# A change to a kernel

A Trainium2 kernel in raw Bass. Each change is traced through the code before it is run; then its result is given, and at the end why.

## The reference

~~~python
import numpy as np
import jax
import jax.numpy as jnp
def _softmax(x, axis=-1):
    return jax.nn.softmax(x, axis=axis)
def _gelu(x):
    return jax.nn.gelu(x, approximate=True)
def _silu(x):
    return jax.nn.silu(x)
def _sigmoid(x):
    return jax.nn.sigmoid(x)
def _layernorm(x, axis=-1, eps=1e-05):
    m = jnp.mean(x, axis=axis, keepdims=True)
    v = jnp.var(x, axis=axis, keepdims=True)
    return (x - m) / jnp.sqrt(v + eps)
def _scatter_add(tgt, idx, src, axis=0):
    return tgt.at[idx].add(src)
def _segment_sum(src, seg, n):
    return jax.ops.segment_sum(src, seg, n)
kernel_name = 'mk_gnn_resnorm_d1_gnn_r8_6c7342'
def setup_inputs(seed: int=0):
    np.random.seed(seed)
    _w = jnp.asarray
    def _rec_inputs():
        import jax
        import jax.numpy as jnp
        _gk = jax.random.key(seed)
        x = -0.0005121 + 1.001 * jax.random.normal(jax.random.fold_in(_gk, 1), (12500, 64), jnp.float32)
        _s = jax.random.randint(jax.random.fold_in(_gk, 2), (100000,), 0, 12500, jnp.int32)
        _d = jax.random.randint(jax.random.fold_in(_gk, 3), (100000,), 0, 12500, jnp.int32)
        _loop = jnp.arange(12500, dtype=jnp.int32)
        src = jnp.concatenate([_s, _d, _loop])
        dst = jnp.concatenate([_d, _s, _loop])
        _o = jnp.argsort(dst, stable=True)
        src = src[_o]
        dst = dst[_o]
        edge_attr_32 = 0.000216709 + 1.00012 * jax.random.normal(jax.random.fold_in(_gk, 12), (212500, 32), jnp.float32)
        return (x, src, dst, edge_attr_32)
    x, src, dst, edge_attr_32 = _rec_inputs()
    def _L0_gnn_setup():
        import jax, jax.numpy as jnp
        import numpy as np
        N_NODES = 6250
        N_EDGES = 100000
        D_NODE = 64
        D_EDGE = 32
        D_HID = 128
        def _mlp(x, W1, b1, W2, b2):
            return jax.nn.relu(x @ W1 + b1) @ W2 + b2
        key = jax.random.key(seed)
        ks = jax.random.split(key, 12)
        inp = {'nodes': jax.random.normal(ks[0], (N_NODES, D_NODE), dtype=jnp.float32), 'row': jax.random.randint(ks[1], (N_EDGES,), 0, N_NODES, dtype=jnp.int32), 'col': jax.random.randint(ks[2], (N_EDGES,), 0, N_NODES, dtype=jnp.int32), 'edge_features': jax.random.normal(ks[3], (N_EDGES, D_EDGE), dtype=jnp.float32)}
        d_in_msg = 2 * D_NODE + D_EDGE
        inp['mW1'] = jax.random.normal(ks[4], (d_in_msg, D_HID), dtype=jnp.float32) / np.sqrt(d_in_msg)
        inp['mb1'] = jnp.zeros((D_HID,), dtype=jnp.float32)
        inp['mW2'] = jax.random.normal(ks[5], (D_HID, D_NODE), dtype=jnp.float32) / np.sqrt(D_HID)
        inp['mb2'] = jnp.zeros((D_NODE,), dtype=jnp.float32)
        d_in_upd = 2 * D_NODE
        inp['uW1'] = jax.random.normal(ks[6], (d_in_upd, D_HID), dtype=jnp.float32) / np.sqrt(d_in_upd)
        inp['ub1'] = jnp.zeros((D_HID,), dtype=jnp.float32)
        inp['uW2'] = jax.random.normal(ks[7], (D_HID, D_NODE), dtype=jnp.float32) / np.sqrt(D_HID)
        inp['ub2'] = jnp.zeros((D_NODE,), dtype=jnp.float32)
        return inp
    _L0_gnn_all = _L0_gnn_setup()
    _L0_gnn_in = {k: v for k, v in _L0_gnn_all.items() if k in ('mW1', 'mb1', 'mW2', 'mb2', 'uW1', 'ub1', 'uW2', 'ub2')}
    del _L0_gnn_all
    return {'x': x, 'src': src, 'dst': dst, 'edge_attr_32': edge_attr_32, 'L0_gnn_mW1': _L0_gnn_in['mW1'], 'L0_gnn_mb1': _L0_gnn_in['mb1'], 'L0_gnn_mW2': _L0_gnn_in['mW2'], 'L0_gnn_mb2': _L0_gnn_in['mb2'], 'L0_gnn_uW1': _L0_gnn_in['uW1'], 'L0_gnn_ub1': _L0_gnn_in['ub1'], 'L0_gnn_uW2': _L0_gnn_in['uW2'], 'L0_gnn_ub2': _L0_gnn_in['ub2']}
def reference(x, src, dst, edge_attr_32, L0_gnn_mW1, L0_gnn_mb1, L0_gnn_mW2, L0_gnn_mb2, L0_gnn_uW1, L0_gnn_ub1, L0_gnn_uW2, L0_gnn_ub2):
    import jax
    import jax.numpy as jnp
    def _L0_gnn_ref(nodes, row, col, edge_features, mW1, mb1, mW2, mb2, uW1, ub1, uW2, ub2):
        import jax, jax.numpy as jnp
        import numpy as np
        N_NODES = 6250
        N_EDGES = 100000
        D_NODE = 64
        D_EDGE = 32
        D_HID = 128
        def _mlp(x, W1, b1, W2, b2):
            return jax.nn.relu(x @ W1 + b1) @ W2 + b2
        msg_in = jnp.concatenate([nodes[row], nodes[col], edge_features], axis=-1)
        messages = _mlp(msg_in, mW1, mb1, mW2, mb2)
        aggregated = jax.ops.segment_sum(messages, col, num_segments=nodes.shape[0])
        upd_in = jnp.concatenate([nodes, aggregated], axis=-1)
        return _mlp(upd_in, uW1, ub1, uW2, ub2)
    x = _layernorm(x + _L0_gnn_ref(x, src, dst, edge_attr_32, L0_gnn_mW1, L0_gnn_mb1, L0_gnn_mW2, L0_gnn_mb2, L0_gnn_uW1, L0_gnn_ub1, L0_gnn_uW2, L0_gnn_ub2), axis=-1)
    return x
_drawn_inputs = setup_inputs
def setup_inputs(seed=0):
    import zlib
    import numpy as np
    out = dict(_drawn_inputs(seed))
    spreads = {'L0_gnn_mb1': (0.0, 0.1),
     'L0_gnn_mb2': (0.0, 0.1),
     'L0_gnn_ub1': (0.0, 0.437),
     'L0_gnn_ub2': (0.0, 0.358)}
    factors = {}
    for name, (base, spread) in spreads.items():
        noise = np.random.default_rng([zlib.crc32(name.encode()), seed]).standard_normal(out[name].shape)
        drawn = base * np.exp(spread * noise) if base else spread * noise
        out[name] = jnp.asarray(drawn.astype(out[name].dtype))
    for name, factor in factors.items():
        out[name] = (out[name] * factor).astype(out[name].dtype)
    return out
~~~

## The kernel

This version passes the check below. Parts that the changes do not touch are left out, as marked.

~~~python
from contextlib import ExitStack
from itertools import count as count_up
import concourse.bass as bass
from concourse import mybir
F32 = mybir.dt.float32
I32 = mybir.dt.int32
ALU = mybir.AluOpType
ACT = mybir.ActivationFunctionType
AX_X = mybir.AxisListType.X
P = 128
N, E = 12500, 212500
D, DE, H = 64, 32, 128
EPS = 1e-5
TILES = 4
GE = TILES * P
PT = 2 * TILES
PW = PT * P
NG = -(-E // GE)
PAIRS = -(-E // PW)
SLOTS = 4
ITERS = PAIRS // SLOTS
LAST_PAIR = PAIRS - 1
LAST_COUNT = E - LAST_PAIR * PW
TAIL = LAST_COUNT - GE
ET = -(-E // P)
WIN = P - DE
WMAX = N - WIN
NC = 256
NP = NC // 2
CHUNKS = N // NC
LAST = (N - CHUNKS * NC) // 2
LAG = 6
ENDS = CHUNKS + 1 - (ITERS - LAG)
NEAR_END = PAIRS - 3
XC = PT * P
XN = N // XC
XLAST = (N - XN * XC) // 4
XL = 2
TABLE = [(q, P if q < XN else XLAST) for q in range(XN + 1)]
RAW = 6
FIRST = RAW + 1
PREP = 3
DFIRST = 6 * SLOTS
SI, SR = LAST_PAIR // 3, 3
ZEROS_ACT = (1, 3)
ZEROS_DVE = (0, 2, 4, 5, 6)
Q_FITS = 7
Q_WEIGHTS = 8
Q_DST = 4
Q_PAIRS = 8
X_AFTER = {0: 3, 1: 4, 3: 5, 5: 6}
CLEAR = 4096
ONES = 100
UPD, Y, SQUARES, SCALE, STORE, PUT = 0, 1, 2, 3, 4, 5
STAGES = ((UPD,), (Y,), (SQUARES,), (SCALE, PUT))
EARLY = 16
COL_FROM = 13
COL_TILE = PT - 1
COL_ACT = 64
COL_LOAD = 16
COL_DVE = 24
COL_ROWS = 8
AHEAD = 2 * SLOTS
COL_GROUP = 3
LAST_ROWS = TILES - 1
LAST_TILES = ((LAST_ROWS, P), (TILES, TAIL))
GR = H + 1
SUM_ROWS = -(-(N + P) // P) * P
assert RAW + SLOTS < COL_FROM <= EARLY and EARLY % AHEAD == 0
assert SLOTS < RAW < 2 * SLOTS and sorted(ZEROS_ACT + ZEROS_DVE) == list(range(-(-(XN + 1) // XL)))
assert PAIRS == SLOTS * ITERS == SI * SR + 1 and 0 < TAIL < P and LAST <= NP == P and len(STAGES) == SLOTS
assert N == 2 * (CHUNKS * NP + LAST) and N == 4 * (XN * 2 * P + XLAST) and ENDS == 3
def gnn_kernel(nc, x, xT, srcT, dst, dstT, edgeT, mW1, mb1, mW2T, mb2, uW1, ub1, uW2, ub2, out):
    table_src = nc.dram_tensor("table_src", (N, H), F32, kind="Internal").ap()
    table_dst = nc.dram_tensor("table_dst", (N, H), F32, kind="Internal").ap()
    sums_d = nc.dram_tensor("sums_d", (SUM_ROWS, GR), F32, kind="Internal").ap()
    with ExitStack() as ctx:
        def sb(name, shape, dt=F32):
            return ctx.enter_context(nc.sbuf_tensor(name, shape, dt))
        def pb(name, shape):
            return ctx.enter_context(nc.psum_tensor(name, shape, F32))
        def sem(name):
            return ctx.enter_context(nc.semaphore(name))
        agg = sb("agg", [P, N])
        xdeg = sb("xdeg", [P, N])
        dst_rel = sb("dst_rel", [P, NG * TILES])
        start_b = sb("start_b", [P, PAIRS])
        start_i = sb("start_i", [1, PAIRS], I32)
        idx_all = sb("idx_all", [P, EARLY * PT], I32)
        idx = sb("idx", [P, AHEAD, PT], I32)
        raw_x = sb("raw_x", [P, RAW - SLOTS, PT, D])
        raw_t = sb("raw_t", [P, PW])
        gath = sb("gath", [P, SLOTS, PW])
# ... lines 94 to 98 left out
        deg = sb("deg", [P, SLOTS])
        place = sb("place", [P, PAIRS])
        lane = sb("lane", [P, 1])
        col_src = sb("col_src", [1, SLOTS, P], I32)
        col_x = sb("col_x", [D, SLOTS, P])
        root = sb("root", [P, 1])
        ident = sb("ident", [P, P])
# ... lines 106 to 149 left out
        g_col_b = lhs[:, 0, GE:GE + P]
        g_spare, g_dcol, g_again, g_to = (deg[:, i:i + 1] for i in range(4))
        mb1b = onehot[:, 0, 0:H]
        g_isrc, g_idst, g_iout = (idx[:, 0, i:i + 1] for i in range(3))
        ps_pre = [pb(f"ps_pre{i}", [P, PW]) for i in range(2)]
        ps_sum = [pb(f"ps_sum{i}", [P, GE]) for i in range(2)]
        ps_node = pb("ps_node", [P, GE])
# ... lines 157 to 183 left out
        xdeg_zero_dve = sem("xdeg_zero_dve")
        idx_first_in = sem("idx_first_in")
        idx_rest_in = sem("idx_rest_in")
        idx_in = [sem(f"idx_in{i}") for i in range(AHEAD)]
        raw_got = [sem(f"raw_got{i}") for i in range(RAW)]
        raw_zero = sem("raw_zero")
        raw_turned = sem("raw_turned")
# ... lines 191 to 195 left out
        first_wins = sem("first_wins")
        pe_steps = sem("pe_steps")
        rhs_made = sem("rhs_made")
        col_src_in = [sem(f"col_src_in{i}") for i in range(SLOTS)]
        cols_act = sem("cols_act")
        cols_dve = sem("cols_dve")
        col_zero = sem("col_zero")
        gath_zero = sem("gath_zero")
        rows_in = [sem(f"rows_in{i}") for i in range(SLOTS)]
        gathered = [sem(f"gathered{i}") for i in range(SLOTS)]
# ... lines 206 to 208 left out
        hsum_made = sem("hsum_made")
# ... lines 210 to 243 left out
        def after(eng, s, value):
            if not isinstance(value, int) or value > 0:
                eng.wait_ge(s, value)
        def let(eng):
            eng.sem_inc(passed, 1)
        def cols(start, count):
            return slice(start, start + count) if isinstance(start, int) else bass.ds(start, count)
        def pair(it, k, back=0):
            it, k = it + (k - back) // SLOTS, (k - back) % SLOTS
            p = it * SLOTS + k
            return None if isinstance(p, int) and not 0 <= p < PAIRS else (p, it, k)
        def is_last(p):
            return isinstance(p, int) and p == LAST_PAIR
        def hot(k, j, m):
            return onehot[0:m, k, j * WIN:(j + 1) * WIN]
        def win(p, k):
            at = 2 * P + (p // 2 * P if isinstance(p, int) and p < PREP else 0)
            return ps_sum[(k + 1) % 2][0:WIN, at:at + P]
        def parts(p):
            return ((0, TILES, P), (TILES, 1, TAIL)) if is_last(p) else ((0, PT, P),)
        def tiles_of(p):
            return [(first + j, m) for first, t, m in parts(p) for j in range(t)]
        def rows_of(p):
            return LAST_ROWS if is_last(p) else PT
        def count_of(p):
            return LAST_COUNT if is_last(p) else PW
        def steps_for_pre(p):
            return 0 if isinstance(p, int) and p < 0 else p + 2 if is_raw(p) else p
        def steps_for_sum(p):
            return 0 if isinstance(p, int) and p < 0 else p + 3
        def steps_for_window(p):
            return p - 2
        def pairs(eng, step, node, tail):
            for it in range(ITERS - 1):
                for k in range(SLOTS):
                    step(it, k)
                    if it >= LAG:
                        for stage in STAGES[k]:
                            node(it - LAG, stage, NP)
            def end(i, stage):
                c = ITERS - LAG + i
                node(c, stage, NP if c < CHUNKS else LAST, i)
            for k in range(SLOTS):
                step(ITERS - 1, k)
                for stage in STAGES[k]:
                    node(ITERS - 1 - LAG, stage, NP)
            end(0, UPD)
            tail(0)
            tail(1)
            end(0, Y)
            end(1, UPD)
            tail(2)
            end(0, SQUARES)
            end(1, Y)
            tail(3)
            end(2, UPD)
            end(0, SCALE)
            end(0, PUT)
            end(1, SQUARES)
            end(2, Y)
            end(1, SCALE)
            end(1, PUT)
            end(2, SQUARES)
            end(2, SCALE)
            end(2, PUT)
        def is_raw(p):
            return isinstance(p, int) and p < RAW
        def raw(r, j):
            return hid[:, r, j * D:(j + 1) * D] if r < SLOTS else raw_x[:, r - SLOTS, j, :]
        def has_cols(p):
            return COL_FROM <= p < PAIRS
        def col_tile(p):
            return LAST_ROWS if is_last(p) else COL_TILE
        def gathers_of(p):
            return rows_of(p) if is_last(p) else PT - has_cols(p)
        def got(p):
            return 16 * sum(gathers_of(q) for q in range(RAW, p + 1) if q % SLOTS == p % SLOTS)
        def col_loads(p):
            return 16 * sum(has_cols(q) for q in range(COL_FROM, p + 1) if q % SLOTS == p % SLOTS)
        def col_batches(p):
            return sum(has_cols(q) for q in range(COL_FROM, p + 1))
        def col_before(p):
            return next((q for q in range(p - SLOTS, COL_FROM - 1, -SLOTS) if has_cols(q)), None)
        def has_rows(p):
            return COL_FROM <= p < LAST_PAIR
        def rows_got(p):
            return 16 * COL_ROWS * sum(has_rows(q) for q in range(p % SLOTS, p + 1, SLOTS))
        col_regs = count_up()
        def load_regs(eng, k, start, count):
            regs = [eng.alloc_register(f"col{next(col_regs)}") for n in range(count)]
            for n in range(0, count, 32):
                eng.load(regs[n:n + 32], col_src[0:1, k, start + n:start + min(n + 32, count)])
            return regs
        def copy_batch(eng, copy, k, start, regs):
            for n in range(0, len(regs), COL_GROUP):
                of = []
                for reg in regs[n:n + COL_GROUP]:
                    src = eng.snap(reg, donate=True, min_val=0, max_val=N - 1)
                    of.append(xdeg[0:D, bass.ds(src, 1)])
                for col in of:
                    eng.lower_ap(col)
                for j, col in enumerate(of):
                    ins = copy(col_x[:, k, start + n + j:start + n + j + 1], col)
            return ins
        def wait_cols(eng, p):
            k = p % SLOTS
            eng.wait_ge(col_src_in[k], col_loads(p))
            if col_before(p) is not None:
                eng.wait_ge(pe_steps, steps_for_pre(col_before(p)))
            let(eng)
        def p_early(p):
            return p < EARLY
        def src_by_tile(p, k, j, m):
            ap = idx_all[0:m, p * PT + j:p * PT + j + 1] if p_early(p) else idx[0:m, p % AHEAD, j:j + 1]
            return bass.IndirectOffsetOnAxis(ap=ap, axis=0)
        HALVES = (slice(0, DFIRST * PT), slice(DFIRST * PT, NG * TILES))
        def free(c, slot):
            return c - slot if isinstance(c, int) else c
        def all_nodes(eng, node, looped=True):
            for c in range(1 if looped else CHUNKS):
                for k in range(UPD, STORE + 1):
# ... lines 365 to 371 left out
        def tiles(eng, tile):
            tile(0, P)
            with eng.Fori(1, ET - 1) as t:
                tile(t, P)
            tile(ET - 1, E - (ET - 1) * P)
        def blocks(eng, part):
            part(0, P)
            with eng.Fori(1, N // P) as b:
                part(b, P)
            part(N // P, N % P)
        def stored(eng, phase):
            for k in range(SLOTS):
                eng.wait_ge(rows_stored[phase][k], 16 * sum(q % SLOTS == k for q, _ in TABLE))
        def load_x(eng, i):
            at = slice(i * XL * XC, min((i + 1) * XL * XC, N))
            eng.dma_start(xdeg[0:D, at], xT[:, at]).then_inc(x_in[i], 16)
# ... lines 388 to 397 left out
        def _(sp):
            def load_dst(half):
                at = HALVES[half]
                sp.dma_start(dst_i[:, at], dstT[:, at]).then_inc(dst_in[half], 16)
            def load_pair(p, it, k):
                count = count_of(p)
                after(sp, pe_steps, steps_for_pre(p - SLOTS))
                sp.dma_start(lhs[WIN:P, k, 0:count], edgeT[:, cols(p * PW, count)]).then_inc(edge_in[k], 16)
                here = dst[cols(p * PW, count)].rearrange("(a n) -> a n", a=1)
                sp.dma_start(dst_t[0:WIN, k, 0:count], here.broadcast_to([WIN, count])).then_inc(dst_b_in[k], 16)
            def load_idx(p):
                if p >= EARLY + AHEAD:
                    sp.wait_ge(hsum_made, p - AHEAD + 1)
                sp.dma_start(idx[:, p % AHEAD, :], srcT[:, cols(p * PT, PT)]).then_inc(idx_in[p % AHEAD], 16)
            win_regs = []
            def load_window(p, it, k):
                if isinstance(p, int) and SLOTS <= p < SLOTS + PREP:
                    sp.wait_ge(first_wins, 1)
                elif not (isinstance(p, int) and p < SLOTS):
                    sp.wait_ge(pe_steps, steps_for_window(p - SLOTS))
                if p < SLOTS:
                    start = sp.value_load(start_i[0:1, cols(p, 1)], min_val=0, max_val=WMAX)
                else:
                    if k == 0:
                        regs = [sp.alloc_register(f"start{p + i}") for i in range(SLOTS)]
                        sp.load(regs, start_i[0:1, p:p + SLOTS])
                        win_regs.extend(regs)
                    start = sp.snap(win_regs.pop(0), donate=True, min_val=0, max_val=WMAX)
                sp.dma_start(xwin[0:D, k, :], xT[:, bass.ds(start, WIN)]).then_inc(win_in[k], 16)
# ... lines 427 to 434 left out
            for q, m in TABLE:
# ... lines 436 to 440 left out
                if q == Q_PAIRS:
                    sp.wait_ge(starts_ready, 1)
                    for p in range(PREP):
                        load_pair(p, 0, p)
                        load_window(p, 0, p)
                    load_window(PREP, 0, PREP)
                    sp.dma_start(idx_all[:, FIRST * PT:], srcT[:, FIRST * PT:EARLY * PT]).then_inc(idx_rest_in, 16)
            sp.wait_ge(fits_ready, 1)
            fit = sp.value_load(fits[0:1, 0:1], min_val=0, max_val=1)
            def step(it, k):
                if isinstance(it, int) and (it, k) == (0, 1):
                    load_dst(1)
                if pair(it, k, -SLOTS):
                    load_window(*pair(it, k, -SLOTS))
                if pair(it, k, -PREP):
                    load_pair(*pair(it, k, -PREP))
                p = it * SLOTS + k
                if has_cols(p + SLOTS):
                    load_cols(p + SLOTS, col_tile(p + SLOTS), P)
                if p + SLOTS == PAIRS:
                    load_cols(p + SLOTS, TILES, TAIL)
                if EARLY <= p + AHEAD - 1 < PAIRS:
                    load_idx(p + AHEAD - 1)
                if has_rows(p + PREP):
                    load_rows(p + PREP, (k + PREP) % SLOTS)
            def load_cols(p, tile, count):
                if has_cols(p - SLOTS):
                    sp.wait_ge(cols_act, col_batches(p - SLOTS))
                    sp.wait_ge(cols_dve, 2 * col_batches(p - SLOTS))
                of = srcT[0:count, cols(min(p, LAST_PAIR) * PT + tile, 1)].rearrange("p a -> a p")
                sp.dma_start(col_src[:, p % SLOTS, 0:count], of, allow_slow_non_contiguous=True).then_inc(col_src_in[p % SLOTS], 16)
            def load_rows(p, k):
                sp.wait_ge(col_src_in[k], col_loads(p))
                sp.wait_ge(hsum_made, p - SLOTS + 1)
                if not has_rows(p - SLOTS):
                    sp.wait_ge(gath_zero, p - COL_FROM + 1)
                let(sp)
                regs = [sp.alloc_register(f"row{next(col_regs)}") for n in range(COL_ROWS)]
                sp.load(regs, col_src[0:1, k, P - COL_ROWS:P])
                for n, reg in enumerate(regs):
                    src = sp.snap(reg, donate=True, min_val=0, max_val=N - 1)
                    q = P - COL_ROWS + n
                    sp.dma_start(gath[q:q + 1, k, COL_TILE * H:PW], table_src[bass.ds(src, 1), :]).then_inc(rows_in[k], 16)
            sp.wait_ge(consts, 1)
            sp.wait_ge(xdeg_zero_act, len(ZEROS_ACT))
            sp.wait_ge(xdeg_zero_dve, len(ZEROS_DVE) + 1)
            by_ones = ones[0:1, 0:ONES].rearrange("p (a n) -> p a n", a=1).broadcast_to([1, N // ONES, ONES])
            sp.dma_start(xdeg[D + 1:D + 2, :].rearrange("p (a n) -> p a n", n=ONES), by_ones).then_inc(ones_in, 16)
            with sp.If(fit == 1):
                stored(sp, 0)
# ... lines 491 to 506 left out
                def load(t, m):
                    if isinstance(t, int) and t == 0:
                        sp.wait_ge(idx_first_in, 16)
                        for r in range(RAW):
                            sp.wait_ge(raw_got[r], 16 * PT)
                    after(sp, g_put, t * 16)
                    let(sp)
                    sp.dma_start(g_isrc[0:m, :], srcT[0:m, cols(t, 1)], allow_slow_non_contiguous=True).then_inc(g_isrc_in, 16)
                    sp.dma_start(g_idst[0:m, :], dstT[0:m, cols(t, 1)], allow_slow_non_contiguous=True).then_inc(g_idst_in, 16)
                    sp.dma_start(g_e[:, 0:m], edgeT[:, cols(t * P, m)]).then_inc(g_e_in, 16)
                tiles(sp, load)
                sp.wait_ge(g_put, 16 * ET)
                def back(b, m):
                    after(sp, g_turn, b)
                    sp.dma_start(g_old[0:m, :], sums_d[cols(b * P, m), :]).then_inc(g_back, 16)
# ... lines 522 to 524 left out
        def _(pool):
            def then(n, ins):
                ins.then_inc(consts, 1)
                pool.wait_ge(consts, n)
# ... lines 529 to 541 left out
            then(10, nc.gpsimd.memset(bound[:, NEAR_END:PAIRS], float(NC * CHUNKS)))
            pool.wait_ge(idx_first_in, 16)
            for r in range(RAW):
                for j in range(PT):
                    pool.indirect_dma_start(raw(r, j), None, x, src_by_tile(r, r % SLOTS, j, P)).then_inc(raw_got[r], 16)
            pool.wait_ge(fits_ready, 1)
            fit = pool.value_load(fits[0:1, 0:1], min_val=0, max_val=1)
            stored(pool, 0)
            def step(it, k):
                p, it, k = pair(it, k)
                if is_raw(p):
                    return
                if p >= RAW + SLOTS:
                    pool.wait_ge(hsum_made, p - SLOTS + 1)
                if not p_early(p):
                    pool.wait_ge(idx_in[p % AHEAD], ((p - EARLY) // AHEAD + 1) * 16)
                let(pool)
                for j, m in tiles_of(p)[0:gathers_of(p)]:
                    pool.indirect_dma_start(gath[0:m, k, j * H:(j + 1) * H], None, table_src, src_by_tile(p, k, j, m)).then_inc(gathered[k], 16)
            with pool.If(fit == 1):
                pool.wait_ge(idx_rest_in, 16)
                pairs(pool, step, lambda *chunk: None, lambda i: None)
            with pool.Else():
                stored(pool, 1)
                pool.wait_ge(lhs_made, 2)
                for p in range(PREP):
                    pool.wait_ge(edge_in[p], 16)
# ... lines 569 to 591 left out
        def _(pe):
# ... lines 593 to 599 left out
            def turn_raw(p):
                pe.wait_ge(raw_got[p], 16 * PT)
                after(pe, hid_made, p - 1)
                for j in range(PT):
                    mm = nc.tensor.transpose(ps_pre[p % 2][0:D, j * P:(j + 1) * P], raw(p, j), ident[:, :])
                mm.then_inc(raw_turned, 1)
# ... lines 606 to 672 left out
                                        start=True, stop=True)
            def step(it, k):
                before = pair(it, k, 1)
                if before and is_raw(before[0]):
                    turn_raw(before[0])
                if pair(it, k, 2):
                    done = summing(*pair(it, k, 2))
                if before and is_raw(before[0]):
                    pre(*before)
                if pair(it, k, -1) and not is_raw(pair(it, k, -1)[0]):
                    done = pre(*pair(it, k, -1))
                if pair(it, k, -PREP):
                    done = window(*pair(it, k, -PREP))
                done.then_inc(pe_steps, 1)
            def tail(i):
                if i in (0, 2):
                    summing(*pair(ITERS, 0, 2 - i // 2)).then_inc(pe_steps, 1)
# ... lines 690 to 736 left out
                def part(b, m):
                    pe.wait_ge(g_back, b * 16 + 16)
                    after(pe, g_copied, 2 * b)
                    nc.tensor.transpose(ps_turn[0][:, 0:m], g_old[0:m, 0:H], ident[0:m, 0:m])
                    nc.tensor.transpose(ps_turn[1][0:D + 1, 0:m], g_old[0:m, GR - D - 1:GR], ident[0:m, 0:m]).then_inc(g_turn, 1)
# ... lines 742 to 744 left out
        def _(act):
# ... lines 746 to 748 left out
            def zeros(i):
                to = xdeg[D:P, i * XL * XC:min((i + 1) * XL * XC, N)]
                nc.scalar.activation(to, ones[D:P, 0:1].broadcast_to([P - D, to.shape[1]]), ACT.Copy, scale=0.0).then_inc(xdeg_zero_act, 1)
# ... lines 752 to 761 left out
            def copy_raw(p):
                act.wait_ge(raw_turned, p + 1)
                after(act, raw_pre, p)
                nc.scalar.copy(raw_t[0:D, :], ps_pre[p % 2][0:D, :]).then_inc(raw_copied, 1)
            def copy_window(p, it, k):
                act.wait_ge(first_wins, 1) if isinstance(p, int) and p < PREP else act.wait_ge(pe_steps, steps_for_window(p))
                after(act, added, 2 * (p - SLOTS))
                nc.scalar.copy(rhs[0:WIN, k, :], win(p, k)).then_inc(rhs_made, 1)
            def copy_rows(q, m):
                act.wait_ge(rows_made, q + 1)
                after(act, rows_stored[0][q % SLOTS], q // SLOTS * 16)
                width = XC if m == P else 4 * H
                nc.scalar.copy(rows[0][0:m, q % SLOTS, 0:width], ps_pre[q % 2][0:m, 0:width]).then_inc(rows_out[0], 1)
            for q, m in TABLE:
# ... lines 776 to 778 left out
                if q == Q_WEIGHTS:
                    act.wait_ge(node_w, 1)
                    nc.scalar.copy(w_agg[:, :], ps_node[:, 0:H]).then_inc(node_w_out, 1)
                    nc.scalar.copy(w_x[D:D + 1, :], ps_node[D:D + 1, H:2 * H]).then_inc(node_w_out, 1)
            act.wait_ge(fits_ready, 1)
            fit = act.value_load(fits[0:1, 0:1], min_val=0, max_val=1)
            act_regs = []
            def first_regs(p, k):
                wait_cols(act, p)
                act_regs.append(load_regs(act, k, 0, COL_LOAD))
            def relu_raw(p):
                after(act, pe_steps, steps_for_sum(p - SLOTS))
                act.wait_ge(raw_pre, p + 1)
                nc.scalar.activation(hid[:, p % SLOTS, :], ps_pre[p % 2][:, :], ACT.Relu).then_inc(hid_made, 1)
                act.wait_ge(hid_made, p + 1)
                act.sem_inc(hsum_made, 1)
            def relu(p, it, k):
                act.wait_ge(hsum_made, p + 1)
                h = hid[:, k, 0:rows_of(p) * H]
                nc.scalar.activation(h, h, ACT.Relu).then_inc(hid_made, 1)
            def relu_last(p, it, k):
                act.wait_ge(pe_steps, steps_for_pre(p))
                for j, m in LAST_TILES:
                    at = slice(j * H, (j + 1) * H)
                    nc.scalar.activation(hid[0:m, k, at], ps_pre[k % 2][0:m, at], ACT.Relu).then_inc(last_made, 1)
            def step(it, k):
                before = pair(it, k, 1)
                if before and is_raw(before[0]):
                    copy_raw(before[0])
                    relu_raw(before[0])
                elif before:
                    relu(*before)
                p = it * SLOTS + k
                to = (k + 2) % SLOTS
                if has_cols(p + 2):
                    if p + 2 == COL_FROM:
                        first_regs(p + 2, to)
                    held = act_regs.pop() + load_regs(act, to, COL_LOAD, COL_LOAD)
                    copy_batch(act, nc.scalar.copy, to, 0, held)
                    for start in range(2 * COL_LOAD, COL_ACT, COL_LOAD):
                        held = load_regs(act, to, start, min(COL_LOAD, COL_ACT - start))
                        done = copy_batch(act, nc.scalar.copy, to, start, held)
                    done.then_inc(cols_act, 1)
                if p + 2 >= COL_FROM and has_cols(p + 3):
                    first_regs(p + 3, (k + 3) % SLOTS)
                if p + 2 == LAST_PAIR:
                    to = PAIRS % SLOTS
                    act.wait_ge(col_src_in[to], col_loads(PAIRS - SLOTS) + 16)
                    act.wait_ge(pe_steps, steps_for_pre(PAIRS - SLOTS))
                    let(act)
                    copy_batch(act, nc.scalar.copy, to, 0, load_regs(act, to, 0, TAIL)).then_inc(cols_act, 1)
                if pair(it, k, 1 - PREP) and pair(it, k, 1 - PREP)[0] >= PREP:
                    copy_window(*pair(it, k, 1 - PREP))
            def tail(i):
                if i == 0:
                    relu_last(*pair(ITERS, 0, 1))
                if i == 1:
                    relu(*pair(ITERS, 0, 1))
# ... lines 837 to 861 left out
                def part(b, m):
                    act.wait_ge(g_turn, b + 1)
                    at = cols(b * P, m)
                    nc.scalar.copy(agg[:, at], ps_turn[0][:, 0:m]).then_inc(g_copied, 1)
                    nc.scalar.copy(xdeg[D:D + 1, at], ps_turn[1][D:D + 1, 0:m]).then_inc(g_copied, 1)
# ... lines 867 to 870 left out
        def _(dve):
            steps = [0]
            def link(ins):
                steps[0] += 1
                ins.then_inc(chain, 1)
                dve.wait_ge(chain, steps[0])
            def zeros(i):
                nc.vector.memset(xdeg[D:P, i * XL * XC:min((i + 1) * XL * XC, N)], 0.0).then_inc(xdeg_zero_dve, 1)
            nc.vector.memset(cent[D:D + 2, :], 0.0).then_inc(cent_zero, 1)
            for i in ZEROS_DVE[0:2]:
                zeros(i)
                if i == 0:
                    nc.vector.memset(w_src[D:P, :], 0.0).then_inc(xdeg_zero_dve, 1)
            nc.vector.memset(raw_t[D:P, :], 0.0).then_inc(raw_zero, 1)
            nc.vector.memset(col_x[:, :, P - COL_ROWS:P], 0.0).then_inc(col_zero, 1)
            zeros(ZEROS_DVE[2])
            nc.vector.memset(agg[:, 0:CLEAR], 0.0).then_inc(cleared, 1)
            dve.wait_ge(consts, 10)
# ... lines 889 to 963 left out
            def load_starts(p):
                regs = [dve.alloc_register(f"start{p + i}") for i in range(SLOTS)]
                dve.load(regs, start_i[0:1, p:p + SLOTS])
                starts.update((p + i, reg) for i, reg in enumerate(regs))
            def place_sums(p):
                at = bass.ds(dve.snap(starts.pop(p), donate=True, min_val=0, max_val=WMAX), WIN)
                dve.lower_ap(agg[:, at])
                dve.lower_ap(xdeg[D:D + 1, at])
                return at
            def add_sums(p, it, k, at=None):
                if at is None:
                    at = place_sums(p)
                dve.wait_ge(pe_steps, steps_for_sum(p))
                after(dve, added, 2 * p)
                nc.vector.tensor_tensor(agg[:, at], agg[:, at], ps_sum[k % 2][:, 0:WIN], ALU.add).then_inc(added, 1)
                nc.vector.tensor_tensor(xdeg[D:D + 1, at], xdeg[D:D + 1, at], ps_sum[k % 2][D:D + 1, P:P + WIN],
                                        ALU.add).then_inc(added, 1)
            def step(it, k):
                if isinstance(it, int) and (it, k) == (1, 0):
                    relative(1)
                before = pair(it, k, 1)
                if before and not is_raw(before[0]):
                    add_gathered(*before)
                if not (isinstance(it, int) and pair(it, k)[0] < 2):
                    onehots(*pair(it, k))
                p = it * SLOTS + k
                if p % SLOTS == SLOTS - 1:
                    load_starts(p - SLOTS + 1)
                at = place_sums(p - 3) if p >= 3 else None
                if has_cols(p + 1):
                    to, start = (k + 1) % SLOTS, COL_ACT + COL_DVE
                    held = load_regs(dve, to, start, P - COL_ROWS - start)
                    done = copy_batch(dve, nc.vector.tensor_copy, to, start, held)
                    if is_last(p + 1):
                        done = copy_batch(dve, nc.vector.tensor_copy, to, P - COL_ROWS, load_regs(dve, to, P - COL_ROWS, COL_ROWS))
                    done.then_inc(cols_dve, 1)
                if has_cols(p + 2):
                    wait_cols(dve, p + 2)
                after_this = pair(it, k, -1)
                if after_this and after_this[0] >= 2:
                    turned(*after_this)
                if pair(it, k, 3):
                    add_sums(*pair(it, k, 3), at)
                if has_cols(p + 2):
                    to = (k + 2) % SLOTS
                    held = load_regs(dve, to, COL_ACT, COL_DVE)
                    copy_batch(dve, nc.vector.tensor_copy, to, COL_ACT, held).then_inc(cols_dve, 1)
            def tail(i):
                if i == 0:
                    add_sums(*pair(ITERS, 0, 3))
                if i == 1:
                    add_gathered(*pair(ITERS, 0, 1))
                if i == 2:
                    add_sums(*pair(ITERS, 0, 2))
                if i == 3:
                    add_sums(*pair(ITERS, 0, 1))
# ... lines 1020 to 1058 left out
                    def then(ins, n):
                        ins.then_inc(g_step, 1)
                        dve.wait_ge(g_step, t * 10 + n)
# ... lines 1062 to 1081 left out
def kernel(**inputs):
# ... lines 1083 to 1087 left out
    def by_tile(a):
        return _np.pad(a, (0, NG * GE - E)).reshape(NG * TILES, P).T
# ... lines 1090 to 1098 left out
    for name, a in zip(names, laid):
        a = _np.ascontiguousarray(a)
        arrays[f"in_{name}_dram"] = a
        args.append(nc.dram_tensor(f"in_{name}_dram", a.shape, _mybir.dt.from_np(a.dtype), kind="ExternalInput").ap())
    args.append(nc.dram_tensor("out_0_dram", (N, D), F32, kind="ExternalOutput").ap())
# ... lines 1104 to 1107 left out
~~~

## The check

Each version is built for the chip and then run in the instruction-level simulator with its race detector on. The run must end, and the outputs must be finite and agree with the reference within bounds. A version can fail by a data race, a semaphore race, a deadlock, NaN or inf, wrong values, a read of memory that it has not written, or a refusal by the build. The simulator fills memory that was never written with NaN and refuses most reads of bytes that still belong to an earlier tile.

## Change 1, to the kernel above

~~~diff
--- before.py
+++ after.py
@@ -4,6 +4,8 @@
 from concourse import mybir
 F32 = mybir.dt.float32
 I32 = mybir.dt.int32
+U16 = mybir.dt.uint16
+U8 = mybir.dt.uint8
 ALU = mybir.AluOpType
 ACT = mybir.ActivationFunctionType
 AX_X = mybir.AxisListType.X
@@ -56,17 +58,20 @@
 EARLY = 16
 COL_FROM = 13
 COL_TILE = PT - 1
+COL_ROWS = 8
 COL_ACT = 64
 COL_LOAD = 16
 COL_DVE = 24
-COL_ROWS = 8
-AHEAD = 2 * SLOTS
-COL_GROUP = 3
+COL_GROUP = 6
+DVE_FROM = COL_ROWS + COL_ACT
+WORD = 4
+COL_MADE = 6
+TAB = (PAIRS + 2) // 2
 LAST_ROWS = TILES - 1
 LAST_TILES = ((LAST_ROWS, P), (TILES, TAIL))
 GR = H + 1
 SUM_ROWS = -(-(N + P) // P) * P
-assert RAW + SLOTS < COL_FROM <= EARLY and EARLY % AHEAD == 0
+assert RAW + SLOTS < COL_FROM <= EARLY and COL_MADE + 4 < COL_FROM < SLOTS * LAG and N * WORD <= 2 ** 16
 assert SLOTS < RAW < 2 * SLOTS and sorted(ZEROS_ACT + ZEROS_DVE) == list(range(-(-(XN + 1) // XL)))
 assert PAIRS == SLOTS * ITERS == SI * SR + 1 and 0 < TAIL < P and LAST <= NP == P and len(STAGES) == SLOTS
 assert N == 2 * (CHUNKS * NP + LAST) and N == 4 * (XN * 2 * P + XLAST) and ENDS == 3
@@ -86,8 +91,7 @@
         dst_rel = sb("dst_rel", [P, NG * TILES])
         start_b = sb("start_b", [P, PAIRS])
         start_i = sb("start_i", [1, PAIRS], I32)
-        idx_all = sb("idx_all", [P, EARLY * PT], I32)
-        idx = sb("idx", [P, AHEAD, PT], I32)
+        idx_all = sb("idx_all", [P, PAIRS * PT], I32)
         raw_x = sb("raw_x", [P, RAW - SLOTS, PT, D])
         raw_t = sb("raw_t", [P, PW])
         gath = sb("gath", [P, SLOTS, PW])
@@ -99,7 +103,8 @@
         deg = sb("deg", [P, SLOTS])
         place = sb("place", [P, PAIRS])
         lane = sb("lane", [P, 1])
-        col_src = sb("col_src", [1, SLOTS, P], I32)
+        col_f = sb("col_f", [P, 2 * TAB])
+        col_tab = sb("col_tab", [P, 2, P], U16)
         col_x = sb("col_x", [D, SLOTS, P])
         root = sb("root", [P, 1])
         ident = sb("ident", [P, P])
@@ -150,7 +155,7 @@
         g_col_b = lhs[:, 0, GE:GE + P]
         g_spare, g_dcol, g_again, g_to = (deg[:, i:i + 1] for i in range(4))
         mb1b = onehot[:, 0, 0:H]
-        g_isrc, g_idst, g_iout = (idx[:, 0, i:i + 1] for i in range(3))
+        g_isrc, g_idst, g_iout = (idx_all[:, i:i + 1] for i in range(3))
         ps_pre = [pb(f"ps_pre{i}", [P, PW]) for i in range(2)]
         ps_sum = [pb(f"ps_sum{i}", [P, GE]) for i in range(2)]
         ps_node = pb("ps_node", [P, GE])
@@ -184,7 +189,7 @@
         xdeg_zero_dve = sem("xdeg_zero_dve")
         idx_first_in = sem("idx_first_in")
         idx_rest_in = sem("idx_rest_in")
-        idx_in = [sem(f"idx_in{i}") for i in range(AHEAD)]
+        idx_last_in = sem("idx_last_in")
         raw_got = [sem(f"raw_got{i}") for i in range(RAW)]
         raw_zero = sem("raw_zero")
         raw_turned = sem("raw_turned")
@@ -196,7 +201,9 @@
         first_wins = sem("first_wins")
         pe_steps = sem("pe_steps")
         rhs_made = sem("rhs_made")
-        col_src_in = [sem(f"col_src_in{i}") for i in range(SLOTS)]
+        cols_listed = sem("cols_listed")
+        cols_turned = sem("cols_turned")
+        cols_tabled = sem("cols_tabled")
         cols_act = sem("cols_act")
         cols_dve = sem("cols_dve")
         col_zero = sem("col_zero")
@@ -318,8 +325,6 @@
             return rows_of(p) if is_last(p) else PT - has_cols(p)
         def got(p):
             return 16 * sum(gathers_of(q) for q in range(RAW, p + 1) if q % SLOTS == p % SLOTS)
-        def col_loads(p):
-            return 16 * sum(has_cols(q) for q in range(COL_FROM, p + 1) if q % SLOTS == p % SLOTS)
         def col_batches(p):
             return sum(has_cols(q) for q in range(COL_FROM, p + 1))
         def col_before(p):
@@ -329,33 +334,33 @@
         def rows_got(p):
             return 16 * COL_ROWS * sum(has_rows(q) for q in range(p % SLOTS, p + 1, SLOTS))
         col_regs = count_up()
-        def load_regs(eng, k, start, count):
+        def load_regs(eng, p, start, count):
+            row, half = p % TAB, p // TAB
             regs = [eng.alloc_register(f"col{next(col_regs)}") for n in range(count)]
             for n in range(0, count, 32):
-                eng.load(regs[n:n + 32], col_src[0:1, k, start + n:start + min(n + 32, count)])
+                eng.load(regs[n:n + 32], col_tab[row:row + 1, half, start + n:start + min(n + 32, count)])
             return regs
+        def column(eng, reg, scaled):
+            if not scaled:
+                return xdeg[0:D, bass.ds(eng.snap(reg, donate=True, min_val=0, max_val=N - 1), 1)]
+            at = eng.snap(reg, donate=True, min_val=0, max_val=(N - 1) * WORD, out_of_modulus=WORD)
+            return xdeg[0:D, :].bitcast(U8)[:, bass.ds(at, WORD)].bitcast(F32)
         def copy_batch(eng, copy, k, start, regs):
             for n in range(0, len(regs), COL_GROUP):
-                of = []
-                for reg in regs[n:n + COL_GROUP]:
-                    src = eng.snap(reg, donate=True, min_val=0, max_val=N - 1)
-                    of.append(xdeg[0:D, bass.ds(src, 1)])
+                of = [column(eng, reg, start + n + j >= COL_ROWS) for j, reg in enumerate(regs[n:n + COL_GROUP])]
                 for col in of:
                     eng.lower_ap(col)
                 for j, col in enumerate(of):
                     ins = copy(col_x[:, k, start + n + j:start + n + j + 1], col)
             return ins
         def wait_cols(eng, p):
-            k = p % SLOTS
-            eng.wait_ge(col_src_in[k], col_loads(p))
+            if p == COL_FROM:
+                eng.wait_ge(cols_tabled, 4)
             if col_before(p) is not None:
                 eng.wait_ge(pe_steps, steps_for_pre(col_before(p)))
             let(eng)
-        def p_early(p):
-            return p < EARLY
-        def src_by_tile(p, k, j, m):
-            ap = idx_all[0:m, p * PT + j:p * PT + j + 1] if p_early(p) else idx[0:m, p % AHEAD, j:j + 1]
-            return bass.IndirectOffsetOnAxis(ap=ap, axis=0)
+        def src_by_tile(p, j, m):
+            return bass.IndirectOffsetOnAxis(ap=idx_all[0:m, p * PT + j:p * PT + j + 1], axis=0)
         HALVES = (slice(0, DFIRST * PT), slice(DFIRST * PT, NG * TILES))
         def free(c, slot):
             return c - slot if isinstance(c, int) else c
@@ -405,10 +410,6 @@
                 sp.dma_start(lhs[WIN:P, k, 0:count], edgeT[:, cols(p * PW, count)]).then_inc(edge_in[k], 16)
                 here = dst[cols(p * PW, count)].rearrange("(a n) -> a n", a=1)
                 sp.dma_start(dst_t[0:WIN, k, 0:count], here.broadcast_to([WIN, count])).then_inc(dst_b_in[k], 16)
-            def load_idx(p):
-                if p >= EARLY + AHEAD:
-                    sp.wait_ge(hsum_made, p - AHEAD + 1)
-                sp.dma_start(idx[:, p % AHEAD, :], srcT[:, cols(p * PT, PT)]).then_inc(idx_in[p % AHEAD], 16)
             win_regs = []
             def load_window(p, it, k):
                 if isinstance(p, int) and SLOTS <= p < SLOTS + PREP:
@@ -444,43 +445,31 @@
                         load_pair(p, 0, p)
                         load_window(p, 0, p)
                     load_window(PREP, 0, PREP)
-                    sp.dma_start(idx_all[:, FIRST * PT:], srcT[:, FIRST * PT:EARLY * PT]).then_inc(idx_rest_in, 16)
+                    sp.dma_start(idx_all[:, FIRST * PT:EARLY * PT], srcT[:, FIRST * PT:EARLY * PT]).then_inc(idx_rest_in, 16)
             sp.wait_ge(fits_ready, 1)
             fit = sp.value_load(fits[0:1, 0:1], min_val=0, max_val=1)
             def step(it, k):
                 if isinstance(it, int) and (it, k) == (0, 1):
                     load_dst(1)
+                if (it, k) == (0, 2):
+                    sp.dma_start(idx_all[:, EARLY * PT:], srcT[:, EARLY * PT:PAIRS * PT]).then_inc(idx_last_in, 16)
                 if pair(it, k, -SLOTS):
                     load_window(*pair(it, k, -SLOTS))
                 if pair(it, k, -PREP):
                     load_pair(*pair(it, k, -PREP))
                 p = it * SLOTS + k
-                if has_cols(p + SLOTS):
-                    load_cols(p + SLOTS, col_tile(p + SLOTS), P)
-                if p + SLOTS == PAIRS:
-                    load_cols(p + SLOTS, TILES, TAIL)
-                if EARLY <= p + AHEAD - 1 < PAIRS:
-                    load_idx(p + AHEAD - 1)
                 if has_rows(p + PREP):
                     load_rows(p + PREP, (k + PREP) % SLOTS)
-            def load_cols(p, tile, count):
-                if has_cols(p - SLOTS):
-                    sp.wait_ge(cols_act, col_batches(p - SLOTS))
-                    sp.wait_ge(cols_dve, 2 * col_batches(p - SLOTS))
-                of = srcT[0:count, cols(min(p, LAST_PAIR) * PT + tile, 1)].rearrange("p a -> a p")
-                sp.dma_start(col_src[:, p % SLOTS, 0:count], of, allow_slow_non_contiguous=True).then_inc(col_src_in[p % SLOTS], 16)
             def load_rows(p, k):
-                sp.wait_ge(col_src_in[k], col_loads(p))
+                if p == COL_FROM:
+                    sp.wait_ge(cols_tabled, 4)
                 sp.wait_ge(hsum_made, p - SLOTS + 1)
                 if not has_rows(p - SLOTS):
                     sp.wait_ge(gath_zero, p - COL_FROM + 1)
                 let(sp)
-                regs = [sp.alloc_register(f"row{next(col_regs)}") for n in range(COL_ROWS)]
-                sp.load(regs, col_src[0:1, k, P - COL_ROWS:P])
-                for n, reg in enumerate(regs):
+                for n, reg in enumerate(load_regs(sp, p, 0, COL_ROWS)):
                     src = sp.snap(reg, donate=True, min_val=0, max_val=N - 1)
-                    q = P - COL_ROWS + n
-                    sp.dma_start(gath[q:q + 1, k, COL_TILE * H:PW], table_src[bass.ds(src, 1), :]).then_inc(rows_in[k], 16)
+                    sp.dma_start(gath[n:n + 1, k, COL_TILE * H:PW], table_src[bass.ds(src, 1), :]).then_inc(rows_in[k], 16)
             sp.wait_ge(consts, 1)
             sp.wait_ge(xdeg_zero_act, len(ZEROS_ACT))
             sp.wait_ge(xdeg_zero_dve, len(ZEROS_DVE) + 1)
@@ -543,7 +532,7 @@
             pool.wait_ge(idx_first_in, 16)
             for r in range(RAW):
                 for j in range(PT):
-                    pool.indirect_dma_start(raw(r, j), None, x, src_by_tile(r, r % SLOTS, j, P)).then_inc(raw_got[r], 16)
+                    pool.indirect_dma_start(raw(r, j), None, x, src_by_tile(r, j, P)).then_inc(raw_got[r], 16)
             pool.wait_ge(fits_ready, 1)
             fit = pool.value_load(fits[0:1, 0:1], min_val=0, max_val=1)
             stored(pool, 0)
@@ -553,11 +542,11 @@
                     return
                 if p >= RAW + SLOTS:
                     pool.wait_ge(hsum_made, p - SLOTS + 1)
-                if not p_early(p):
-                    pool.wait_ge(idx_in[p % AHEAD], ((p - EARLY) // AHEAD + 1) * 16)
+                if p == EARLY:
+                    pool.wait_ge(idx_last_in, 16)
                 let(pool)
                 for j, m in tiles_of(p)[0:gathers_of(p)]:
-                    pool.indirect_dma_start(gath[0:m, k, j * H:(j + 1) * H], None, table_src, src_by_tile(p, k, j, m)).then_inc(gathered[k], 16)
+                    pool.indirect_dma_start(gath[0:m, k, j * H:(j + 1) * H], None, table_src, src_by_tile(p, j, m)).then_inc(gathered[k], 16)
             with pool.If(fit == 1):
                 pool.wait_ge(idx_rest_in, 16)
                 pairs(pool, step, lambda *chunk: None, lambda i: None)
@@ -673,6 +662,11 @@
                                         start=True, stop=True)
             def step(it, k):
                 before = pair(it, k, 1)
+                if it * SLOTS + k == COL_MADE + 1:
+                    pe.wait_ge(cols_listed, 2)
+                    for half in range(2):
+                        ins = nc.tensor.transpose(ps_node[0:TAB, half * P:(half + 1) * P], col_f[:, half * TAB:(half + 1) * TAB], ident[:, :])
+                    ins.then_inc(cols_turned, 1)
                 if before and is_raw(before[0]):
                     turn_raw(before[0])
                 if pair(it, k, 2):
@@ -783,9 +777,9 @@
             act.wait_ge(fits_ready, 1)
             fit = act.value_load(fits[0:1, 0:1], min_val=0, max_val=1)
             act_regs = []
-            def first_regs(p, k):
+            def first_regs(p):
                 wait_cols(act, p)
-                act_regs.append(load_regs(act, k, 0, COL_LOAD))
+                act_regs.append(load_regs(act, p, COL_ROWS, COL_LOAD))
             def relu_raw(p):
                 after(act, pe_steps, steps_for_sum(p - SLOTS))
                 act.wait_ge(raw_pre, p + 1)
@@ -812,21 +806,19 @@
                 to = (k + 2) % SLOTS
                 if has_cols(p + 2):
                     if p + 2 == COL_FROM:
-                        first_regs(p + 2, to)
-                    held = act_regs.pop() + load_regs(act, to, COL_LOAD, COL_LOAD)
-                    copy_batch(act, nc.scalar.copy, to, 0, held)
-                    for start in range(2 * COL_LOAD, COL_ACT, COL_LOAD):
-                        held = load_regs(act, to, start, min(COL_LOAD, COL_ACT - start))
-                        done = copy_batch(act, nc.scalar.copy, to, start, held)
+                        first_regs(p + 2)
+                    held = act_regs.pop() + load_regs(act, p + 2, COL_ROWS + COL_LOAD, COL_LOAD)
+                    copy_batch(act, nc.scalar.copy, to, COL_ROWS, held)
+                    for start in range(COL_ROWS + 2 * COL_LOAD, DVE_FROM, COL_LOAD):
+                        done = copy_batch(act, nc.scalar.copy, to, start, load_regs(act, p + 2, start, COL_LOAD))
                     done.then_inc(cols_act, 1)
                 if p + 2 >= COL_FROM and has_cols(p + 3):
-                    first_regs(p + 3, (k + 3) % SLOTS)
+                    first_regs(p + 3)
                 if p + 2 == LAST_PAIR:
-                    to = PAIRS % SLOTS
-                    act.wait_ge(col_src_in[to], col_loads(PAIRS - SLOTS) + 16)
                     act.wait_ge(pe_steps, steps_for_pre(PAIRS - SLOTS))
                     let(act)
-                    copy_batch(act, nc.scalar.copy, to, 0, load_regs(act, to, 0, TAIL)).then_inc(cols_act, 1)
+                    held = load_regs(act, PAIRS, 0, TAIL)
+                    copy_batch(act, nc.scalar.copy, PAIRS % SLOTS, 0, held).then_inc(cols_act, 1)
                 if pair(it, k, 1 - PREP) and pair(it, k, 1 - PREP)[0] >= PREP:
                     copy_window(*pair(it, k, 1 - PREP))
             def tail(i):
@@ -882,7 +874,7 @@
                 if i == 0:
                     nc.vector.memset(w_src[D:P, :], 0.0).then_inc(xdeg_zero_dve, 1)
             nc.vector.memset(raw_t[D:P, :], 0.0).then_inc(raw_zero, 1)
-            nc.vector.memset(col_x[:, :, P - COL_ROWS:P], 0.0).then_inc(col_zero, 1)
+            nc.vector.memset(col_x[:, :, 0:COL_ROWS], 0.0).then_inc(col_zero, 1)
             zeros(ZEROS_DVE[2])
             nc.vector.memset(agg[:, 0:CLEAR], 0.0).then_inc(cleared, 1)
             dve.wait_ge(consts, 10)
@@ -990,12 +982,22 @@
                 if p % SLOTS == SLOTS - 1:
                     load_starts(p - SLOTS + 1)
                 at = place_sums(p - 3) if p >= 3 else None
+                if p == COL_MADE:
+                    dve.wait_ge(idx_last_in, 16)
+                    for at_f, at_i in ((slice(0, LAST_PAIR), slice(COL_TILE, LAST_PAIR * PT, PT)),
+                                       (slice(LAST_PAIR, 2 * TAB), slice(LAST_PAIR * PT + LAST_ROWS, LAST_PAIR * PT + LAST_ROWS + 2 * TAB - LAST_PAIR))):
+                        nc.vector.tensor_copy(col_f[:, at_f], idx_all[:, at_i]).then_inc(cols_listed, 1)
+                if p == COL_MADE + 2:
+                    dve.wait_ge(cols_turned, 1)
+                    for half in range(2):
+                        for at_c, scale in ((slice(0, COL_ROWS), 1.0), (slice(COL_ROWS, P), float(WORD))):
+                            nc.vector.tensor_scalar(col_tab[0:TAB, half, at_c], ps_node[0:TAB, half * P + at_c.start:half * P + at_c.stop],
+                                                    scale, None, ALU.mult).then_inc(cols_tabled, 1)
                 if has_cols(p + 1):
-                    to, start = (k + 1) % SLOTS, COL_ACT + COL_DVE
-                    held = load_regs(dve, to, start, P - COL_ROWS - start)
-                    done = copy_batch(dve, nc.vector.tensor_copy, to, start, held)
+                    to, start = (k + 1) % SLOTS, DVE_FROM + COL_DVE
+                    done = copy_batch(dve, nc.vector.tensor_copy, to, start, load_regs(dve, p + 1, start, P - start))
                     if is_last(p + 1):
-                        done = copy_batch(dve, nc.vector.tensor_copy, to, P - COL_ROWS, load_regs(dve, to, P - COL_ROWS, COL_ROWS))
+                        done = copy_batch(dve, nc.vector.tensor_copy, to, 0, load_regs(dve, p + 1, 0, COL_ROWS))
                     done.then_inc(cols_dve, 1)
                 if has_cols(p + 2):
                     wait_cols(dve, p + 2)
@@ -1006,8 +1008,8 @@
                     add_sums(*pair(it, k, 3), at)
                 if has_cols(p + 2):
                     to = (k + 2) % SLOTS
-                    held = load_regs(dve, to, COL_ACT, COL_DVE)
-                    copy_batch(dve, nc.vector.tensor_copy, to, COL_ACT, held).then_inc(cols_dve, 1)
+                    held = load_regs(dve, p + 2, DVE_FROM, COL_DVE)
+                    copy_batch(dve, nc.vector.tensor_copy, to, DVE_FROM, held).then_inc(cols_dve, 1)
             def tail(i):
                 if i == 0:
                     add_sums(*pair(ITERS, 0, 3))
~~~

### Trace

1. Hunks in order.
- Constants: `COL_GROUP` goes from 3 to 6. `DVE_FROM`, `WORD`, `COL_MADE` and `TAB` are new, `AHEAD` is gone.
- SBUF: `idx_all` grows to [128, 1664] and `idx` goes. `col_f` [128, 210] and `col_tab` [128, 2, 128] uint16 replace `col_src`. The fallback names `g_isrc`, `g_idst`, `g_iout` move to `idx_all` columns 0 to 2.
- Semaphores: `idx_in[]` and `col_src_in[]` go. `idx_last_in`, `cols_listed`, `cols_turned` and `cols_tabled` come.
- Helpers: `load_regs` reads `col_tab`, `column` adds a byte-offset view of `xdeg`, `wait_cols` waits for `cols_tabled` once.
- SP: `load_idx` and `load_cols` go, one index DMA comes at step (0, 2), and row DMAs target partitions 0 to 7.
- Pool: one wait on `idx_last_in` at p == 16.
- PE: two transposes into `ps_node` at step 7.
- ACT: columns 8 to 71, and 0 to 19 for the tail.
- DVE: memset of `col_x` columns 0 to 7, listing at step 6, table at step 8, columns 72 to 95 and 96 to 127.

2. Numbers. `PW` = 1024, `PAIRS` = 208, `LAST_PAIR` = 207, `LAST_COUNT` = 532, `TAIL` = 20, `TAB` = 105. `NG * TILES` = 416 * 4 = 1664 = `PAIRS * PT`. The three index DMAs cover columns 0:56 (its issuing line is left out), 56:128 and 128:1664. No gap.

3. Do the lists have matching widths? `slice(7, 1656, 8)` gives 207 columns for `col_f[:, 0:207]`. The second is 1659:1662 into 207:210, three columns. Column 207 is tile 3 of the last pair, 208 is tile 4 (the tail), and 209 is padding from `by_tile`, which pads with zeros. All 210 are written before the transposes.

4. Is the table indexed alike by its readers? Pair 13 reads row 13, half 0. Pair 104 reads row 104, half 0. Pair 105 reads row 0, half 1. Pair 207 reads row 102, half 1, and `PAIRS` = 208 reads row 103, half 1. The transposes put `col_f` columns 0:105 in `ps_node[0:105, 0:128]` and 105:210 in 128:256. That agrees.

5. Values. Columns 0:8 hold the index and 8:128 hold the index times 4, at most 49996, which fits uint16 and is exact in fp32. `column(eng, reg, start + n + j >= COL_ROWS)` chooses by the absolute column, so the ACT tail starting at 0 takes eight unscaled, then twelve scaled. A byte start that is a multiple of 4 is aligned for the F32 view. `tensor_scalar` has one PSUM input and a 2-byte SBUF output, legal on VectorE.

6. Column coverage per pair. ACT takes 8:40 from held registers, then starts 40 and 56, ending at 72. DVE takes 72:96, then 96:128. Columns 0:8 come from the row DMAs into `gath` partitions 0:8, with `col_x` zeros there. For pair 207 DVE copies 0:8 itself, after `wait_cols`, which waits for PE to finish pair 203 in that slot. The `gath` memset line is left out; the wait on `gath_zero` before the row DMA remains.

7. Is `ps_node` free at PE step 7? ACT reads the weights from it before `relu_raw`, and PE waits on `hid_made` in `turn_raw`, which follows those reads. `node` starts at it = 6, step 24. DVE reads at step 8, with columns 0:256 of one 2 KiB bank. The wait on `cols_turned` orders the reads after the writes, and later sums consumed by DVE steps precede step 24.

8. Deadlock? PE step 7 waits for `cols_listed` 2, given at DVE step 6 before `add_sums(3)`, whose wait is `pe_steps` >= 6, the end of PE step 5. DVE step 8 waits for PE step 7. SP step 2 issues the last index DMA after `load_pair(4)`, which needs only `pe_steps` 2. SP step 10 waits for `cols_tabled` 4, made at DVE step 8. No cycle shows; `onehots` and `turned` are left out.

9. Who orders the listing's reads of `idx_all`? The lines are `dve.wait_ge(idx_last_in, 16)` and then `tensor_copy(col_f[:, at_f], idx_all[:, at_i])`. The first copy reads columns 7, 15, ..., 1655. `idx_last_in` covers only columns 128 and up. Columns 7 to 55 came under `idx_first_in`: Pool waits for it, gathers, raises `raw_got`, PE waits on that, and DVE has waited on `pe_steps`. That portion closes transitively.

10. Columns 63, 71, ..., 127 came under `idx_rest_in`. The printed wait is Pool's, `pool.wait_ge(idx_rest_in, 16)`. Does it reach DVE by step 6? Pool returns for p < 6, and its first gather after that wait is p = 6, raising `gathered[2]`. DVE takes that pair in `add_gathered(*before)` at step 7. At step 6 `before` is pair 5, which is raw, so it is skipped. Raw gathers were issued before that wait. `hsum_made` for raw pairs comes from ACT. SP does not wait for `idx_rest_in` before issuing the last DMA. No printed semaphore path orders the 56:128 write before the DVE read.

11. Does queue order cover it? Both DMAs leave SP. The Trainium skill's page "DMA: Bandwidth & Descriptors" says completion is not FIFO per issuing engine, but that a semaphore write lands after earlier writes of the same SDMA engine. Both DMAs have 128 partitions and so use 16 engines, so on silicon the later full count probably implies the earlier data. Whether a detector credits that, rather than requiring the first DMA's own semaphore as the page's rules advise, is not printed. This remains an open race finding.

12. Fallback. `g_isrc`, `g_idst` and `g_iout` are columns 0:3, written after SP waits for `idx_first_in` and all `raw_got`; 56:128 is disjoint. The column-128 DMA is in `step`, which belongs to the fitting branch.

13. Space. `idx_all` and `idx` together go from 768 to 6656 bytes, `col_f` adds 840, `col_tab` 512, and `col_src` gives back 2048: about 5.2 KB net per partition. With allocations left out, the total cannot be formed.

14. Removed SP waits on `cols_act` and `cols_dve` guarded `col_src` reuse; `col_tab` is written once and needs none. Pool's index waits collapse to `idx_last_in` at p == 16, after which the buffer never changes.

15. Weighing. Arithmetic, tables, slots and the new handshakes hold. The weak access is the DVE listing of columns 63 to 127 at step 6, with no wait on the DMA that writes them. The forecast is a data race there, tempered by the ordered increments of two DMAs on the same engines.

Verdict before the run: it fails with a data race (chance of passing: 45 in 100).

### Result

The version passed the check. It also gave the right result on a Trainium2 chip.

## Why change 1 passed

A near version produced NaN or inf:

~~~text
NonfiniteError: ps_node has 8 nan elements, 0.9523809523809524%
~~~

From that version to this one:

~~~diff
--- before.py
+++ after.py
@@ -986,5 +986,5 @@
                     dve.wait_ge(idx_last_in, 16)
                     for at_f, at_i in ((slice(0, LAST_PAIR), slice(COL_TILE, LAST_PAIR * PT, PT)),
-                                       (slice(LAST_PAIR, LAST_PAIR + 2), slice(LAST_PAIR * PT + LAST_ROWS, LAST_PAIR * PT + LAST_ROWS + 2))):
+                                       (slice(LAST_PAIR, 2 * TAB), slice(LAST_PAIR * PT + LAST_ROWS, LAST_PAIR * PT + LAST_ROWS + 2 * TAB - LAST_PAIR))):
                         nc.vector.tensor_copy(col_f[:, at_f], idx_all[:, at_i]).then_inc(cols_listed, 1)
                 if p == COL_MADE + 2:
~~~

`TAB` is (208 + 2) // 2 = 105, so `col_f` has 210 columns and PE transposes all of them in two halves. The lists need only 209: 207 full pairs, then columns 207 and 208 for the last pair's tile 3 and its tail. Column 209 serves no pair, yet it becomes row 104 of half 1, which `tensor_scalar` reads through `ps_node[0:TAB, ...]`.

The passing slice `slice(LAST_PAIR, 2 * TAB)` is three wide and takes `idx_all` 1659:1662, so column 209 receives what `by_tile` padded. The near slice stopped at `LAST_PAIR + 2`, leaving it unwritten.

The message matches: the first operation on half 1 reads 105 rows by 8 columns, 840 elements, and 8 of 840 is 0.952 %, one row. In `in.T @ identity` a bad column of `in` reaches only its own output row. The deciding rule comes from the check: unwritten memory is NaN, and here a NaN operand stops the run. `load_regs` reaches at most row 103 of half 1, so on a chip the near fault would likely harm nothing (not run).

The other risk, columns 63 to 127 of `idx_all` under `idx_rest_in`, also holds. Both index DMAs come from SP over 128 partitions, so k = 16. The Trainium skill's page "DMA: Bandwidth & Descriptors" says each engine's increment lands only after all its earlier writes.

The trace in hindsight. Step 3 was right: it counted `slice(LAST_PAIR, 2 * TAB)` as three columns and found all 210 written before the transposes, which is exactly the point on which the near version failed.

Steps 11 and 15 went wrong. Step 10 correctly found no separate path from `idx_rest_in` to the DVE listing. Step 11 then had the ordering in hand: two SP DMAs, 128 partitions each, the same 16 engines, and an increment that lands after every earlier write of its engine. It still left the race open by supposing that the detector might demand the first DMA's own semaphore. Step 15 called this "no wait on the DMA that writes them" and made it the forecast. `dve.wait_ge(idx_last_in, 16)` asks for the full count, and the DMA that raises it is issued after the `FIRST * PT:EARLY * PT` one, so by the page both had landed. Completion is not FIFO per issuing engine in general; what differs here is that the later DMA uses all 16 engines. How the detector models this is not printed; the run shows only that it raised nothing.

To carry over. When a table is rounded up to an even count, check that the padding column is written too, because a transpose over the full width reads it. When a wait names only the later of two DMAs from one issuing engine, check whether the later one runs on all 16 SDMA engines and the wait asks for its full count before calling it a race.
